# A change to a kernel

A Trainium2 kernel in raw Bass. Each change is traced through the code before it is run; then its result is given, and at the end why.

## The inputs

From the reference program:

~~~python
kernel_name = 'mk_adj_resnorm_d4_adj_r2_d7a6da'
~~~

The reference program's inputs, by name, type and shape:

~~~text
x: float32 [128, 64, 256]
adj: float32 [128, 64, 64]
nodemask: bool [128, 64]
L0_gnn_W_qkv: float32 [256, 1536]
L0_gnn_W_out: float32 [512, 256]
L0_gnn_b_out: float32 [256]
L1_gnn_W: float32 [256, 512]
L2_gnn_W1: float32 [512, 256]
L2_gnn_b1: float32 [512]
L2_gnn_gamma: float32 [512]
L2_gnn_beta: float32 [512]
L2_gnn_W2: float32 [256, 512]
L2_gnn_b2: float32 [256]
L3_gnn_Wqk: float32 [256, 256]
L3_gnn_bqk: float32 [256]
L3_gnn_Wl: float32 [256, 256]
L3_gnn_bl: float32 [256]
L3_gnn_Wr: float32 [256, 256]
L3_gnn_Wd: float32 [256, 1]
L3_gnn_bd: float32 [256]
~~~

## The kernel

This version passes the check below. Parts that the changes do not touch are left out, as marked.

~~~python
from contextlib import ExitStack
import concourse.bass as bass
from concourse import mybir
ALU = mybir.AluOpType
ACT = mybir.ActivationFunctionType
AX = mybir.AxisListType
F32 = mybir.dt.float32
F32R = mybir.dt.float32r
BF16 = mybir.dt.bfloat16
U8 = mybir.dt.uint8
P = 128
N = 64
D = 256
B = 128
# ... lines 15 to 17 left out
T = 4
GRP = B * N // (T * P)
TOK = T * P
C = D // P
HP = H // 2
HC = HID // P
NBIAS = 2 * D
EPS_LN = 1e-5
# ... lines 26 to 83 stand in the diff
    "sum0_ready": 2, "stats0": 4, "mv0": 4, "var0": 2, "rstd0": 2, "x1_ready": 2,
    "turn1_hi": 2, "turn1_lo": 2, "agg_hi": 2, "agg_lo": 2,
    "edge_ready": 1, "deg_ready": 1, "degmax": 1, "rdeg_ready": 1, "meanA_ready": 1, "ht_ready": 1,
    "cntmax": 1, "be_ready": 1, "bht_ready": 1, "dsum": 1, "dsign": 2, "dsafe": 1, "drec": 1, "dn_ready": 1,
    "g_ready": 1, "meanT_ready": 1, "gT_ready": 1,
    "sum1_ready": 2, "stats1": 4, "mv1": 4, "var1": 2, "rstd1": 2, "x2_ready": 2,
    "spread_hi": 2, "spread_lo": 2, "relu_ready": 4, "hT_hi": 4, "hT_lo": 4, "sq_ready": 4, "sqsum": 3, "msq_ready": 1,
# ... lines 91 to 96 left out
def graph_layers(nc, x, x_t, adj, adj_row0, mask_rows, wqkv, w_out, b_out, w_mean_t, w1_t, b1_c, gamma_c, beta_c, w2_t, b2,
                 wqk_t, bqk_c, wl_t, bl, wr_t, wd_r, bd_r, ident_c, ones3_c, mrow_c, out):
    with ExitStack() as ctx:
        def sb(name, shape, dt=F32):
            return ctx.enter_context(nc.sbuf_tensor(name, shape, dt))
        def split(name, shape):
            return [sb(name + "_hi", shape, F32R), sb(name + "_lo", shape, F32R)]
# ... lines 104 to 134 left out
        masks = sb("masks", [4, T * (P + N)], U8)
        mi = sb("mi", [4, T, P], BF16)
        mj = sb("mj", [4, T, N], BF16)
        xTin = sb("xTin", [P, C, TOK])
# ... lines 139 to 145 stand in the diff
        kT = sb("kT", [P, HP, TOK])
        v = sb("v", [P, T, 2, HP, DH])
        prob = sb("prob", [P, T, HP, 2, N])
        smax = sb("smax", [P, T, 2 * HP])
        ssum = sb("ssum", [P, T, 2 * HP])
        srec = sb("srec", [P, T, 2 * HP])
# ... lines 152 to 166 stand in the diff
        dpos = sb("dpos", [P, T])
        dneg = sb("dneg", [P, T])
# ... lines 169 to 195 stand in the diff
        rstd = [sb(f"rstd{i}", [P, T]) for i in range(5)]
        def lent(ap, n, m):
            return ap.rearrange("p (c n) -> p c n", n=m)[:, 0:n, :]
        def flat(ap):
            return ap.rearrange("p t n -> p (t n)")
        raw_q, raw_k, raw_v = r[:, 0:2, :], r[:, 2:4, :], lent(flat(xl[1][:, :, :]), C, HID)
# ... lines 202 to 211 stand in the diff
        weights_in = ctx.enter_context(nc.semaphore("weights_in"))
        qkv_in = [ctx.enter_context(nc.semaphore(f"{n}_weights_in")) for n in "qkv"]
# ... lines 214 to 220 left out
        zero_ready = ctx.enter_context(nc.semaphore("zero_ready"))
        parted = ctx.enter_context(nc.semaphore("parted"))
# ... lines 223 to 229 stand in the diff
        def unit(k):
            return prob[:, k - k % 2:k - k % 2 + 2, :, k % 2, :]
# ... lines 232 to 260 stand in the diff
        x_g = x.rearrange("(g t h) n d -> g (h n) t d", t=T, h=2)
        out_g = out.rearrange("(g t h) n d -> g (h n) t d", t=T, h=2)
        xT_g = x_t.rearrange("(c p) (g n) -> g p c n", p=P, n=TOK)
        adj_g = adj.rearrange("(g t h) n m -> g (h n) t m", t=T, h=2)
        adj_h = adj.rearrange("(g t h) n m -> g h n t m", t=T, h=2)
        mask_g = mask_rows.rearrange("a (g n) -> g a n", n=T * (P + N))
        block = ctx.enter_context(nc.Block())
        @block.sync
        def _(sp):
            sp.dma_start(mcst[:, :], mrow_c).then_inc(early_in, 16)
            sp.dma_start(ident[:, :], ident_c).then_inc(early_in, 16)
            sp.dma_start(onesf, ones3_c).then_inc(early_in, 16)
            def load(n, a, b):
                if n is not None:
                    sp.wait_ge(*count("xT_lo", n, 2, 1))
                    for c in range(C):
                        sp.dma_start(xTin[:, c, :], xT_g[n][:, c, :]).then_inc(SEM["xT_in"], 16)
                if a is not None:
                    sp.wait_ge(*count("mask_rows", a, 2, 1))
                    apart(sp, a)
                    sp.dma_start(masks[:, :], mask_g[a]).then_inc(SEM["mask_in"], 16)
                    sp.wait_ge(*count("mix_sum", a, 1, 1))
                    sp.dma_start(adjA[:, :, :], adj_g[a]).then_inc(SEM["adjA_in"], 16)
# ... lines 284 to 300 stand in the diff
            for i, w in enumerate((raw_q, raw_k, raw_v)):
                sp.dma_start(w, wqkv[i].rearrange("(c k) n -> k c n", k=P)).then_inc(qkv_in[i], 16)
            sp.dma_start(raw_o, w_out.rearrange("(c k) n -> k c n", k=P)).then_inc(wo_in, 16)
            load(1, 0, None)
            matrix(raw_1, w1_t)
            sp.wait_ge(weights_ready, 1)
# ... lines 307 to 309 left out
            sp.wait_ge(weights_ready, 2)
            matrix(raw_lr[:, 0:C, :], wl_t)
            matrix(raw_lr[:, C:2 * C, :], wr_t)
# ... lines 313 to 336 stand in the diff
                pool.wait_ge(*count("x_in", g, 16))
                pool.tensor_tensor(xin[:, :, :], xin[:, :, :],
                                   bout[:, :].rearrange("p (a d) -> p a d", a=1).broadcast_to([P, T, D]),
                                   ALU.add).then_inc(SEM["xb_ready"], 1)
            def inv_root(g, layer, name, lo, hi, k):
# ... lines 342 to 344 left out
                pool.tensor_scalar(var[layer][:, lo:hi], mv[layer][:, lo:hi, 1], EPS_LN, None,
                                   ALU.add).then_inc(SEM[f"var{n}"], 1)
# ... lines 347 to 349 left out
            def graph_a(g, i):
                pool.wait_ge(*count("rdeg_ready", g, 1))
                pool.wait_ge(*count("adjB_in", g, 32))
                pool.wait_ge(*filled("meanT", 0, g, 1))
                pool.tensor_tensor(meanA[:, :, :], adjB[:, :, :],
                                   rdeg[:, :].rearrange("p (t a) -> p t a", a=1).broadcast_to([P, T, P]),
                                   ALU.mult).then_inc(SEM["meanA_ready"], 1)
            def graph_b(g, i):
                pool.wait_ge(*count("be_ready", g, 1))
                pool.wait_ge(*count("ht_ready", g, 1))
                pool.tensor_tensor(bhT[:, :, :], hT0[:, :, :],
                                   be[:, :].rearrange("p (t a) -> p t a", a=1).broadcast_to([P, T, P]),
                                   ALU.mult).then_inc(SEM["bht_ready"], 1)
            def sqsum(g, i):
                pool.wait_ge(*count("sq_ready", g, i + 1))
                if i > 1:
                    pool.wait_ge(*count("sqsum", g, i - 1))
                pool.tensor_tensor(r[:, 0, :], r[:, 0, :], r[:, i, :], ALU.add).then_inc(SEM["sqsum"], 1)
            def mean_h(g, i):
# ... lines 369 to 380 left out
            def gate_argument(g, i):
                pool.wait_ge(*count("sqsum", g, HC - 1))
                pool.tensor_tensor(gate[:, :, :], wd[:, :].rearrange("p (a d) -> p a d", a=1).broadcast_to([P, T, D]),
                                   deg[:, :].rearrange("p (t a) -> p t a", a=1).broadcast_to([P, T, D]),
                                   ALU.mult).then_inc(SEM["z_ready"], 1)
                pool.wait_ge(*count("z_ready", g, 1))
                pool.tensor_tensor(gate[:, :, :], gate[:, :, :],
                                   bd[:, :].rearrange("p (a d) -> p a d", a=1).broadcast_to([P, T, D]),
                                   ALU.add).then_inc(SEM["z_ready"], 1)
            def split_low(g, i):
                for c in range(C):
                    pool.wait_ge(*count("xT_hi", g, c + 1))
                    pool.tensor_tensor(xT[1][:, c, :], xTin[:, c, :], xT[0][:, c, :].bitcast(F32),
                                       ALU.subtract).then_inc(SEM["xT_lo"], 1)
            def soft(g, k):
                u = unit(k)
                pool.wait_ge(*count("rsum_ready", g, k + 1))
                pool.tensor_tensor(rows_of(u), rows_of(u), srec[:, k, :].rearrange("p (h a) -> p h a", a=1)
                                   .broadcast_to([P, 2 * HP, N]), ALU.mult).then_inc(SEM["prob_ready"], 1)
                pool.wait_ge(*count("prob_ready", g, k + 1))
                pool.wait_ge(*count("mix_ready", g, 1))
                t = k - k % 2
                pool.tensor_tensor(u, u, mix[:, t:t + 2, :].rearrange("p t (a n) -> p t a n", a=1)
                                   .broadcast_to([P, 2, HP, N]), ALU.add).then_inc(SEM["attn_ready"], 1)
            steps = {
                "soft": soft, "mask": residual,
                "norm0": lambda g, i: inv_root(g, 0, "0", 2 * i, 2 * i + 2, i),
                "graph_a": graph_a, "graph_b": graph_b, "gate": gate_argument, "split_low": split_low,
                "mean": lambda g, i: inv_root(g, 1, "1", 2 * i, 2 * i + 2, i),
                "hyper": lambda g, i: inv_root(g, 2, "2", 2 * i, 2 * i + 2, i),
# ... lines 411 to 417 stand in the diff
                return ap.rearrange("(a n) -> a n", a=1).broadcast_to([n, ap.shape[0]])
            act.dma_start(gam[:, :], gamma_c).then_inc(bias_in, 16)
            act.dma_start(bet[:, :], beta_c).then_inc(bias_in, 16)
            act.dma_start(b1c[:, :], b1_c).then_inc(bias_in, 16)
            act.dma_start(b2row[:, 0:D], row(b2, 1)).then_inc(bias_in, 16)
            act.dma_start(b2row[:, D:2 * D], row(bl, 1)).then_inc(bias_in, 16)
# ... lines 424 to 430 stand in the diff
                    act.wait_ge(*count("xT_in", g, 32))
                    act.wait_ge(*filled("v", T - 1, g, 1))
                    act.activation(xT[0][:, c, :], xTin[:, c, :], ACT.Copy).then_inc(SEM["xT_hi"], 1)
            def copy_out(g, fill, i, dst, ready, func=ACT.Copy, **kw):
                act.wait_ge(*filled(fill, i, g))
                src = bank_of(fill, i)
                act.activation(dst, src[:, :], func, **kw).then_inc(SEM[ready], 1)
            def mixmat(g, i):
                act.wait_ge(*count("adjA_in", g, 16))
                act.activation(expA[:, :, :], adjA[:, :, :], ACT.Exp, scale=-1.0).then_inc(SEM["expA_ready"], 1)
            def val(g, i):
# ... lines 442 to 446 left out
                ins.then_inc(SEM["v_ready"], 1)
            def shift(g, k):
# ... lines 449 to 451 left out
            def pv(g, i):
                act.wait_ge(*filled("oT", i, g))
# ... lines 454 to 456 left out
            def graph_a(g, i):
# ... lines 458 to 462 left out
            def up(g, i):
# ... lines 464 to 466 left out
            def hid_hi(g, i):
                act.wait_ge(*count("relu_ready", g, i + 1))
                act.activation(hT[0][:, i, :], r[:, i, :], ACT.Copy).then_inc(SEM["hT_hi"], 1)
            def sq(g, i):
                act.wait_ge(*count("hT_lo", g, i + 1))
                act.activation(r[:, i, :], r[:, i, :], ACT.Square).then_inc(SEM["sq_ready"], 1)
            def mean_h(g, i):
                act.wait_ge(*filled("down", i, g))
                act.activation(mean2[:, i:i + 1], bank_of("down", i)[:, D:D + 1], ACT.Square,
                               scale=1.0 / HID).then_inc(SEM["mean2_ready"], 1)
            def hyper(g, i):
# ... lines 478 to 480 left out
            def qk(g, i):
                copy_out(g, "qk", i, qkT[:, i, :], "qk_tanh", ACT.Tanh, scale=0.25, bias=bqk[:, i:i + 1])
            steps = {
# ... lines 484 to 488 left out
                "turn1": lambda g, i: copy_out(g, "turn1", i, x1T[0][:, i, :], "turn1_hi"),
                "agg": lambda g, i: copy_out(g, "agg", i, aggT[0][:, i, :], "agg_hi"),
                "graph_m": lambda g, i: copy_out(g, "meanT", 0, flat(meanT[:, :, :]), "meanT_ready"),
                "graph_d": lambda g, i: copy_out(g, "gT", 0, flat(gT[:, :, :]), "gT_ready"),
                "spread": lambda g, i: copy_out(g, "spread", i, spT[0][:, i, :], "spread_hi"),
                "hid_hi": hid_hi, "sq": sq, "mean_h": mean_h,
                "turn3": lambda g, i: copy_out(g, "turn3", i, xgT[0][:, i, :], "turn3_hi"),
# ... lines 496 to 502 stand in the diff
            def setup(ins):
                done[0] += 1
# ... lines 505 to 539 left out
            def other_weights(i):
                if i == 0:
# ... lines 542 to 544 left out
                    for c in range(HC):
                        dve.tensor_scalar(xl[2][:, c, :], raw_2[:, c, :], bet[:, c:c + 1], None,
                                          ALU.mult).then_inc(setup_dve, 1)
                    done[0] += HC
                    dve.wait_ge(setup_dve, done[0])
# ... lines 550 to 556 stand in the diff
                    split_weight(wqk, raw_qk)
                if i == 2:
                    three_parts([row0p[:, :, k] for k in range(3)], row0, gmat[:, 0, 0:T * GRP],
                                gT[:, 0, 0:T * GRP])
                    dve.wait_ge(t_full, 1)
                    dve.tensor_copy(tbc[:, :], bank[7][:, 0:D]).then_inc(setup_dve, 1)
# ... lines 563 to 574 left out
            def pv(g, i):
# ... lines 576 to 593 left out
            def mask(g, i):
                dve.wait_ge(*count("mask_in", g, 16))
                dve.scalar_tensor_tensor(out=mi[:, :, :], in0=masks[:, 0:T * P].rearrange("p (t n) -> p t n", n=P),
                                         scalar=mcst[:, 0:1], in1=mcst[:, 1:1 + P].rearrange("p (a n) -> p a n", a=1)
                                         .broadcast_to([4, T, P]), op0=ALU.max, op1=ALU.mult)\
                   .then_inc(SEM["mask_rows"], 1)
                dve.tensor_scalar(flat(mj[:, :, :]), masks[:, T * P:T * (P + N)], mcst[:, 0:1], None,
                                  ALU.max).then_inc(SEM["mask_rows"], 1)
# ... lines 602 to 615 stand in the diff
                src = bank_of(fill, k // 2)[:, :].rearrange("p (h n) -> p h n", n=N)
                dve.tensor_reduce(smax[:, k, :], src, AX.X, ALU.max).then_inc(SEM["max_ready"], 1)
                dve.wait_ge(*count("max_ready", g, k + 1))
                dve.tensor_tensor(rows_of(unit(k)), src, wide(smax[:, k, :], N),
                                  ALU.subtract).then_inc(SEM["shift_ready"], 1)
            def soft(g, k):
                dve.wait_ge(*count("exp_ready", g, k + 1))
                dve.tensor_reduce(ssum[:, k, :], rows_of(unit(k)), AX.X, ALU.add).then_inc(SEM["sum_ready"], 1)
                dve.wait_ge(*count("sum_ready", g, k + 1))
                dve.reciprocal(srec[:, k, :], ssum[:, k, :]).then_inc(SEM["rsum_ready"], 1)
            def norm0(g, i):
                lo, hi = 2 * i, 2 * i + 2
                dve.wait_ge(*filled("out0", i, g))
                src = bank_of("out0", i)
                dve.wait_ge(*count("xb_ready", g, 1))
# ... lines 631 to 636 left out
            def scale0(g, i):
# ... lines 638 to 640 left out
            def graph_a(g, i):
                dve.wait_ge(*count("adjB_in", g, 32))
                dve.tensor_scalar(edge[:, :, :], adjB[:, :, :], 0.0, None, ALU.not_equal).then_inc(SEM["edge_ready"], 1)
                dve.tensor_reduce(deg[:, :], adjB[:, :, :], AX.X, ALU.add).then_inc(SEM["deg_ready"], 1)
# ... lines 645 to 648 left out
            def graph_b(g, i):
# ... lines 650 to 652 left out
                dve.tensor_reduce(dsum[:, :], src[:, T:4 * T].rearrange("p (t k) -> p t k", k=3), AX.X,
                                  ALU.add).then_inc(SEM["dsum"], 1)
# ... lines 655 to 666 left out
                dve.tensor_tensor(dn[:, :], drec[:, :], dpos[:, :], ALU.mult).then_inc(SEM["dn_ready"], 1)
            def graph_c(g, i):
# ... lines 669 to 671 left out
                ins = dve.tensor_tensor(gmat[:, :, :], src[:, :].rearrange("p (t n) -> p t n", t=T),
                                        wide(dn[:, :], P), ALU.mult)
                ins.then_inc(SEM["g_ready"], 1)
            def mean(g, i):
                lo, hi = 2 * i, 2 * i + 2
# ... lines 677 to 683 stand in the diff
                dve.wait_ge(*count("sum1_ready", g, i + 1))
                norm(g, 1, xl[1], lo, hi)
            def hid_lo(g, i):
# ... lines 687 to 689 left out
            def stat(g, i):
                dve.wait_ge(*filled("stat", 0, g))
                dve.tensor_scalar(msq[:, :], bank_of("stat", 0)[:, 0:T], 1.0 / HID, EPS_LN, ALU.mult,
                                  ALU.add).then_inc(SEM["msq_ready"], 1)
            def evict(g, i):
                dve.wait_ge(*count("rstd_h", g, i + 1))
                ins = dve.scalar_tensor_tensor(out=yw[:, i, :], in0=bank_of("down", i)[:, 0:D], scalar=rstd[4][:, i:i + 1],
                                               in1=tbc[:, :], op0=ALU.mult, op1=ALU.add)
                ins.then_inc(SEM["down_ready"], 1)
            def qk(g, i):
                dve.wait_ge(*count("qk_tanh", g, i + 1))
                dve.tensor_scalar(qkT[:, i, :], qkT[:, i, :], 1.0, None, ALU.add).then_inc(SEM["qk_ready"], 1)
            def hyper(g, i):
                lo, hi = 2 * i, 2 * i + 2
# ... lines 704 to 709 stand in the diff
                dve.wait_ge(*count("sum2_ready", g, i + 1))
                norm(g, 2, xl[2], lo, hi)
            def gated(g, k):
                scale(g, 2, xl[2], 2 * k, 2 * k + 2, "x3_ready", k)
                dve.wait_ge(*count("x3_ready", g, k + 1))
                dve.wait_ge(*count("gate_ready", g, k + 1))
                dve.scalar_tensor_tensor(out=flat(xg[:, 2 * k:2 * k + 2, :]),
                                         in0=flat(gate[:, 2 * k:2 * k + 2, :]), scalar=1.0,
                                         in1=flat(xl[2][:, 2 * k:2 * k + 2, :]),
                                         op0=ALU.add, op1=ALU.mult).then_inc(SEM["xg_ready"], 1)
# ... lines 720 to 727 stand in the diff
                dve.wait_ge(*count("simsum", g, 1))
                dve.tensor_scalar(simeps[:, :], simsum[:, :], 64e-6, None, ALU.add).then_inc(SEM["simeps"], 1)
# ... lines 730 to 732 left out
                dve.tensor_tensor(smat[:, :, :], sim[:, :, :], wide(simrec[:, :], P), ALU.mult).then_inc(SEM["s_ready"], 1)
            def out3(g, i):
                lo, hi = 2 * i, 2 * i + 2
                dve.wait_ge(*filled("out3", i, g))
# ... lines 737 to 742 left out
            steps = {
                "mask": mask, "mixmat": mixmat, "shift": shift, "soft": soft, "pv": pv, "norm0": norm0,
                "graph_a": graph_a, "graph_b": graph_b, "graph_c": graph_c, "mean": mean, "hyper": hyper,
                "hid_lo": hid_lo, "stat": stat, "evict": evict,
                "qk": qk, "sim": simi, "out3": out3, "gated": gated,
                "scale0": scale0,
                "scale1": lambda g, i: [scale(g, 1, xl[1], 2 * k, 2 * k + 2, "x2_ready", k) for k in range(2)],
                "scale3": lambda g, i: [scale(g, 3, xl[3], 2 * k, 2 * k + 2, "x4_ready", k) for k in range(2)],
                "turn1": low_chunk(x1T, "turn1", "turn1"), "agg": low_chunk(aggT, "agg", "agg"),
# ... lines 752 to 758 stand in the diff
            def product(out_ap, pairs, ready=(), fresh=True, last=True):
                for j, (l, rr) in enumerate(pairs):
# ... lines 761 to 770 left out
            def mixmat(g, i):
                pe.wait_ge(*count("mask_rows", g, 2))
                pe.wait_ge(*emptied("mixmat", 0, g))
# ... lines 774 to 787 left out
            def proj(name, w, g, i):
                if isinstance(g, int) and g == 0 and i == 0:
                    pe.wait_ge(weights_ready, 1 if name == "q" else 2)
                pe.wait_ge(*count("xT_lo", g, 2))
                pe.wait_ge(*emptied(name, i, g))
                dst = bank_of(name, i)
                now_full(product(dst[:, :], [(chunk(w, c, slice(i * P, (i + 1) * P)), chunk(xT, c)) for c in range(C)]), name, i)
            def val(g, i):
                if isinstance(g, int) and g == 0 and i == 0:
                    pe.wait_ge(weights_ready, 3)
                pe.wait_ge(*emptied("v", i, g))
                dst = bank_of("v", i)
                now_full(product(dst[:, :], [(tile_of(xT, c, i), chunk(wv, c)) for c in range(C)]), "v", i)
            def score(g, i):
                pe.wait_ge(*count("q_ready", g, HP))
                pe.wait_ge(*count("k_ready", g, HP))
                pe.wait_ge(*emptied("s_odd", i, g))
                dst = [bank_of("s_even", i), bank_of("s_odd", i)]
                apart(pe, g)
                for e in range(2):
                    for k in range(2):
                        pe.matmul(dst[e][:, k * HP * N:(k + 1) * HP * N], mi[:, 2 * i + k, :],
                                  mj[:, 2 * i + k:2 * i + k + 1, :].broadcast_to([4, HP, N]),
# ... lines 811 to 823 left out
            def turnp(g, i):
                pe.wait_ge(*count("attn_ready", g, i - i % 2 + 2))
                pe.wait_ge(*emptied("pT", i, g))
# ... lines 827 to 831 left out
            def pv(g, i):
                if i % 2:
                    return
                pe.wait_ge(*count("pT_ready", g, i + 2))
                pe.wait_ge(*count("v_ready", g, i + 2))
                for odd in range(2):
                    pe.wait_ge(*emptied("oT", i + odd, g))
# ... lines 839 to 864 left out
            def out0(g, i):
# ... lines 866 to 868 left out
                pe.wait_ge(*count("oT_lo", g, 2 * i + 2))
                pe.wait_ge(*emptied("out0", i, g))
                two_tiles("out0", i, lambda t: [(tile_of(oT, p, t % 2), chunk(wo, p)) for p in range(HP)])
            def turned(name, g, i, src, ready, n):
                pe.wait_ge(*emptied(name, i, g))
# ... lines 874 to 879 left out
            def graph_a(g, i):
                pe.wait_ge(*count("edge_ready", g, 1))
                pe.wait_ge(*emptied("ht", 0, g))
# ... lines 883 to 886 left out
            def graph_b(g, i):
                pe.wait_ge(*count("ht_ready", g, 1))
                pe.wait_ge(*emptied("cnt", 0, g))
# ... lines 890 to 897 left out
            def graph_c(g, i):
                pe.wait_ge(*count("bht_ready", g, 1))
                pe.wait_ge(*emptied("sym", 0, g))
# ... lines 901 to 904 left out
            def graph_m(g, i):
                pe.wait_ge(*count("meanA_ready", g, 1))
                pe.wait_ge(*emptied("meanT", 0, g))
# ... lines 908 to 911 left out
            def graph_d(g, i):
                pe.wait_ge(*count("g_ready", g, 1))
                pe.wait_ge(*emptied("gT", 0, g))
# ... lines 915 to 918 left out
            def gathered(name, g, i, src, mat, halves=None):
                pe.wait_ge(*emptied(name, i, g))
# ... lines 921 to 927 left out
            def agg(g, i):
                pe.wait_ge(*count("meanT_ready", g, 1))
                gathered("agg", g, i, xl[0], meanT)
            def mean(g, i):
# ... lines 932 to 934 left out
                pe.wait_ge(*emptied("mean", i, g))
                two_tiles("mean", i, lambda t: [(tile_of(x1T, c, t), chunk(wm, c)) for c in range(C)]
                          + [(tile_of(aggT, c, t), chunk(wm, C + c)) for c in range(C)],
                          ready=[count("agg_lo", g, c + 1) for c in range(C)])
            def spread(g, i):
                pe.wait_ge(*count("gT_ready", g, 1))
                gathered("spread", g, i, xl[1], gT, "x2_ready")
            def up(g, i):
                if isinstance(g, int) and g == 0 and i == 0:
                    pe.wait_ge(weights_ready, 9)
                pe.wait_ge(*emptied("up", i, g))
# ... lines 946 to 948 left out
            def down(g, i):
                pe.wait_ge(*emptied("down", i, g))
                now_full(product(bank_of("down", i)[:, 0:D + 2], [(tile_of(hT, c, i), chunk(w2, c)) for c in range(HC)],
                                 [count("hT_lo", g, c + 1) for c in range(HC)]), "down", i)
            def stat(g, i):
                pe.wait_ge(*count("sqsum", g, HC - 1))
                pe.wait_ge(*emptied("stat", 0, g))
# ... lines 956 to 960 left out
            def hyper(g, i):
                pe.wait_ge(*count("down_ready", g, 2 * i + 2))
                pe.wait_ge(*emptied("hyper", i, g))
# ... lines 964 to 969 left out
            def qk(g, i):
                pe.wait_ge(*emptied("qk", i, g))
# ... lines 972 to 974 left out
            def simi(g, i):
                pe.wait_ge(*count("qk_ready", g, 2))
                pe.wait_ge(*emptied("sim", 0, g))
# ... lines 978 to 983 left out
            def turn_s(g, i):
                pe.wait_ge(*count("s_ready", g, 1))
                pe.wait_ge(*emptied("turn_s", 0, g))
# ... lines 987 to 990 left out
            def agg3_(g, i):
                pe.wait_ge(*count("sT_ready", g, 1))
                gathered("agg3", g, i, xg, sT)
            def out3(g, i):
                pe.wait_ge(*emptied("out3", i, g))
                two_tiles("out3", i, lambda t: [(tile_of(xgT, c, t), chunk(wlr, C + c)) for c in range(C)]
                          + [(tile_of(agg3, c, t), chunk(wlr, c)) for c in range(C)], D,
                          [count("agg3_lo", g, c + 1) for c in range(C)])
            steps = {
                "mixmat": mixmat, "q": lambda g, i: proj("q", wq, g, i), "k": lambda g, i: proj("k", wk, g, i),
                "v": val, "score": score, "turnp": turnp, "pv": pv, "out0": out0,
                "turn1": lambda g, i: turned("turn1", g, i, xl[0], "x1_ready", 2),
                "graph_a": graph_a, "graph_b": graph_b, "graph_m": graph_m, "graph_c": graph_c, "graph_d": graph_d, "agg": agg,
                "mean": mean, "spread": spread, "up": up,
                "down": down, "stat": stat, "hyper": hyper,
# ... lines 1006 to 1012 stand in the diff
    from concourse import mybir as _mybir
    from concourse.bass_utils import run_bass_kernel_spmd as _run
    a = {k: _np.asarray(v) for k, v in inputs.items()}
# ... lines 1016 to 1038 left out
    for name, arr in arrays.items():
        arr = _np.ascontiguousarray(arr)
        maps[f"in_{name}"] = arr
        args.append(nc.dram_tensor(f"in_{name}", arr.shape, _mybir.dt.from_np(arr.dtype), kind="ExternalInput").ap())
# ... lines 1043 to 1046 left out
~~~

## The check

Each version is built for the chip and then run in the instruction-level simulator with its race detector on. The run must end, and the outputs must be finite and agree with the reference within bounds. A version can fail by a data race, a semaphore race, a deadlock, NaN or inf, wrong values, a read of memory that it has not written, or a refusal by the build. The simulator fills memory that was never written with NaN and refuses most reads of bytes that still belong to an earlier tile. The race detector takes semaphore waits and drains, with what follows from them, as order. Queue order serves between TensorE's matmuls and transposes, except in the row-tile case below; on another engine it does not order a compute instruction's write after an earlier compute instruction's read, whatever the distance. It also counts as data races, when nothing orders them, two engines on one PSUM bank and 32-partition quadrant, reads included; two matmuls from different row tiles of one tiling mode into one bank and quadrant; and two Pool instructions in which different Q7 cores both read or both write the same 16 partitions, the cores being counted from each operand's start partition. A wait on an engine's compute instruction covers its earlier compute instructions. Most reads of SBUF or PSUM bytes last written under another tensor's name are refused, padding included.

## Change 1, to the kernel above

~~~diff
--- before.py
+++ after.py
@@ -26,58 +26,50 @@
 MIX = 0.33
 BIG = 2.0 ** 120
 SCHEDULE = [
-    ("A", "k", 1), ("B", "graph_a", 0), ("C", "scale3", 0), ("B", "turn1", 0), ("A", "mask", 0), ("B", "turn1", 1),
-    ("A", "k", 2), ("B", "graph_b", 0), ("B", "graph_m", 0), ("A", "k", 3), ("B", "agg", 0), ("A", "mixmat", 0),
-    ("B", "agg", 1), ("A", "score", 0), ("A", "shift", 0), ("B", "graph_c", 0), ("A", "shift", 1), ("B", "mean", 0),
-    ("B", "mean", 1), ("B", "graph_d", 0), ("A", "v", 0), ("B", "scale1", 0), ("A", "v", 1), ("A", "soft", 0),
-    ("A", "soft", 1), ("A", "v", 2), ("B", "spread", 0), ("B", "spread", 1), ("A", "v", 3), ("B", "up", 0),
-    ("B", "up", 1), ("B", "hid_hi", 0), ("B", "hid_lo", 0), ("B", "up", 2), ("B", "hid_hi", 1), ("B", "hid_lo", 1),
-    ("B", "up", 3), ("B", "sq", 0), ("B", "hid_hi", 2), ("B", "hid_lo", 2), ("B", "sq", 1), ("B", "sqsum", 1),
-    ("B", "hid_hi", 3), ("B", "hid_lo", 3), ("B", "sq", 2), ("B", "sqsum", 2), ("A", "shift", 2), ("A", "score", 1), ("A", "shift", 3),
-    ("B", "sq", 3), ("B", "sqsum", 3), ("B", "gate", 0), ("A", "soft", 2),
-    ("A", "turnp", 0), ("B", "down", 0), ("B", "down", 1), ("B", "stat", 0), ("B", "mean_h", 0), ("B", "mean_h", 1),
-    ("A", "turnp", 1), ("B", "evict", 0), ("B", "evict", 1), ("A", "soft", 3), ("B", "down", 2), ("B", "down", 3),
-    ("B", "mean_h", 2), ("B", "mean_h", 3), ("B", "evict", 2), ("B", "evict", 3), ("B", "hyper", 0),
-    ("A", "pv", 0), ("A", "pv", 1), ("B", "hyper", 1), ("A", "turnp", 2), ("A", "turnp", 3), ("B", "gated", 0),
-    ("A", "out0", 0), ("B", "gated", 1), ("N", "split_low", 0), ("N", "split", 0), ("A", "pv", 2), ("A", "pv", 3),
-    ("B", "turn3", 0), ("B", "turn3", 1), ("A", "norm0", 0), ("N", "q", 0), ("B", "qk", 0), ("B", "qk", 1),
-    ("A", "out0", 1), ("B", "sim", 0), ("N", "q", 1), ("N", "q", 2), ("B", "turn_s", 0), ("N", "k", 0),
-    ("A", "norm0", 1), ("A", "scale0", 0), ("B", "agg3", 0), ("B", "agg3", 1), ("A", "scale0", 1), ("B", "out3", 0),
-    ("B", "out3", 1), ("N", "q", 3),
+    ("A", "k", 1), ("B", "graph_a", 0), ("B", "turn1", 0), ("A", "mask", 0), ("B", "turn1", 1), ("D", "turn3", 0),
+    ("A", "k", 2), ("D", "turn3", 1), ("B", "graph_b", 0), ("D", "qk", 0), ("B", "graph_m", 0), ("D", "qk", 1),
+    ("A", "k", 3), ("D", "sim", 0), ("B", "agg", 0), ("D", "turn_s", 0), ("B", "graph_c", 0), ("D", "agg3", 0),
+    ("A", "mixmat", 0), ("D", "agg3", 1), ("B", "agg", 1), ("D", "out3", 0), ("A", "score", 0), ("D", "out3", 1),
+    ("A", "shift", 0), ("D", "scale3", 0), ("A", "shift", 1), ("B", "mean", 0), ("B", "mean", 1), ("B", "graph_d", 0),
+    ("A", "v", 0), ("B", "scale1", 0), ("A", "v", 1), ("A", "soft", 0), ("A", "soft", 1), ("A", "v", 2),
+    ("B", "spread", 0), ("B", "spread", 1), ("A", "v", 3), ("B", "up", 0), ("B", "up", 1), ("B", "hid_hi", 0),
+    ("B", "hid_lo", 0), ("B", "up", 2), ("B", "hid_hi", 1), ("B", "hid_lo", 1), ("B", "up", 3), ("B", "sq", 0),
+    ("B", "hid_hi", 2), ("B", "hid_lo", 2), ("B", "sq", 1), ("B", "sqsum", 1), ("B", "hid_hi", 3), ("B", "hid_lo", 3),
+    ("B", "sq", 2), ("B", "sqsum", 2), ("A", "shift", 2), ("A", "score", 1), ("A", "shift", 3), ("B", "sq", 3),
+    ("B", "sqsum", 3), ("B", "gate", 0), ("A", "soft", 2), ("A", "turnp", 0), ("B", "down", 0), ("B", "down", 1),
+    ("B", "stat", 0), ("B", "mean_h", 0), ("B", "mean_h", 1), ("A", "turnp", 1), ("B", "evict", 0), ("B", "evict", 1),
+    ("A", "soft", 3), ("B", "down", 2), ("B", "down", 3), ("B", "mean_h", 2), ("B", "mean_h", 3), ("B", "evict", 2),
+    ("B", "evict", 3), ("B", "hyper", 0), ("A", "pv", 0), ("A", "pv", 1), ("B", "hyper", 1), ("A", "turnp", 2),
+    ("A", "turnp", 3), ("B", "gated", 0), ("A", "out0", 0), ("B", "gated", 1), ("N", "split_low", 0),
+    ("N", "split", 0), ("A", "pv", 2), ("A", "pv", 3), ("A", "norm0", 0), ("N", "q", 0), ("A", "out0", 1),
+    ("N", "q", 1), ("N", "q", 2), ("N", "k", 0), ("A", "norm0", 1), ("A", "scale0", 0), ("A", "scale0", 1),
+    ("N", "q", 3),
 ]
 FILLS = {"graph_a": ["ht"], "graph_b": ["cnt"], "graph_c": ["sym"], "graph_m": ["meanT"], "graph_d": ["gT"],
          "score": ["s_even", "s_odd"], "turnp": ["pT"], "pv": ["oT"],
          "split": [], "split_low": [], "mask": [], "shift": [], "soft": [], "gate": [],
          "gated": [], "norm0": [], "scale0": [], "scale1": [], "scale3": [],
          "hid_hi": [], "hid_lo": [], "sq": [], "sqsum": [], "mean_h": [], "evict": []}
-BANK = {}
-PER_BANK = [0] * 8
+OFFSET = {"N": 0, "A": 1, "B": 2, "D": 3}
+SEQ = [[] for _ in range(8)]
+PLACE = {}
 _turn = {True: 0, False: 4}
-_order = []
 for _s, _n, _i in SCHEDULE:
     for _f in FILLS.get(_n, [_n]):
-        _order.append((_turn[_s != "B"], _s == "N", _f, _i))
-        _turn[_s != "B"] = (_turn[_s != "B"] + 1) % 4 + (4 if _s == "B" else 0)
-for _k in range(8):
-    _here = [x for x in _order if x[0] == _k]
-    assert [x[1] for x in _here] == sorted(x[1] for x in _here)
-    for _, _, _f, _i in sorted(_here, key=lambda x: not x[1]):
-        BANK[(_f, _i)] = (_k, PER_BANK[_k])
-        PER_BANK[_k] += 1
-BEFORE = {}
-for _key, (_b, _c) in BANK.items():
-    _prev = (_c - 1) % PER_BANK[_b]
-    BEFORE[_key] = (_b, next(k for k, v in BANK.items() if v == (_b, _prev)), 1 if _c == 0 else 0)
+        _half = _s in "NA"
+        PLACE[(_f, _i)] = (_turn[_half], len(SEQ[_turn[_half]]))
+        SEQ[_turn[_half]].append((_f, _i, OFFSET[_s]))
+        _turn[_half] = (_turn[_half] + 1) % 4 + (0 if _half else 4)
 READ_OUT = {
-    "mixmat": "mm_ready", "q": "q_ready", "k": "k_ready", "v": "v_ready", "pT": "pT_ready", "oT": "oT_lo",
+    "mixmat": "mix_ready", "q": "q_ready", "k": "k_ready", "v": "v_ready", "pT": "pT_ready", "oT": "oT_lo",
     "out0": "sum0_ready", "turn1": "turn1_lo", "agg": "agg_lo", "mean": "sum1_ready", "ht": "ht_ready",
     "cnt": "dsum", "sym": "g_ready", "meanT": "meanT_ready", "gT": "gT_ready", "spread": "spread_lo",
     "up": "relu_ready", "stat": "msq_ready", "down": "down_ready", "hyper": "sum2_ready", "turn3": "turn3_lo",
     "qk": "qk_tanh", "sim": "sim_ready", "turn_s": "sT_ready", "agg3": "agg3_lo", "out3": "sum3_ready",
 }
 PER = {
-    "xT_in": 32, "x_in": 16, "adjA_in": 16, "adjB_in": 32, "mask_in": 16, "out_done": 32, "xT_hi": 2, "xT_lo": 2, "mask_rows": 2,
-    "xb_ready": 1, "expA_ready": 1, "mm_ready": 1, "mix_sum": 1, "mix_ready": 1,
+    "xT_in": 32, "x_in": 16, "adjA_in": 16, "adjB_in": 32, "adjC_in": 32, "mask_in": 16, "out_done": 32, "xT_hi": 2, "xT_lo": 2, "mask_rows": 2,
+    "xb_ready": 1, "expA_ready": 1, "mix_sum": 1, "mix_ready": 1,
     "q_ready": 4, "k_ready": 4, "v_ready": 4,
     "max_ready": 4, "shift_ready": 4, "exp_ready": 4, "sum_ready": 4, "rsum_ready": 4, "prob_ready": 4,
     "attn_ready": 4, "pT_ready": 4, "oT_hi": 4, "oT_lo": 4,
@@ -139,7 +131,6 @@
         xT = split("xT", [P, C, TOK])
         xin = sb("xin", [P, T, D])
         adjA = sb("adjA", [P, T, N])
-        mm01 = sb("mm01", [P, T, N])
         mix = sb("mix", [P, T, N])
         expA = mix
         qT = sb("qT", [P, HP, TOK])
@@ -152,15 +143,13 @@
         pT = sb("pT", [P, 2, HP, P])
         oT = split("oT", [P, HP, 2 * P])
         adjB = sb("adjB", [P, T, P])
-        edge = sb("edge", [P, T, P], BF16)
         deg = sb("deg", [P, T])
         degm = sb("degm", [P, T])
         rdeg = sb("rdeg", [P, T])
-        meanA = sb("meanA", [P, T, P])
+        meanA = adjB
         meanT = sb("meanT", [P, T, P])
         hT0 = sb("hT0", [P, T, P])
         bhT = sb("bhT", [P, T, P])
-        hTb = sb("hTb", [P, T, P], BF16)
         cntm = sb("cntm", [P, T])
         dsum = sb("dsum", [P, T])
         be = sb("be", [P, T])
@@ -169,27 +158,30 @@
         dsafe = sb("dsafe", [P, T])
         drec = sb("drec", [P, T])
         dn = sb("dn", [P, T])
-        gmat = sb("gmat", [P, T, P])
-        gT = sb("gT", [P, T, P])
+        gmat = hT0
+        gT = meanT
+        def low_half(ap):
+            return ap.rearrange("p t n -> p (t n)")[:, 0:T * P // 2].bitcast(BF16).rearrange("p (t n) -> p t n", t=T)
+        edge, hTb = low_half(meanT[:, :, :]), low_half(bhT[:, :, :])
         hT = split("hT", [P, HC, TOK])
         x1T = part(hT, slice(None), slice(0, C))
         aggT = part(hT, slice(None), slice(C, 2 * C))
-        agg3 = aggT
         spT = split("spT", [P, C, TOK])
-        xgT = spT
         r = sb("r", [P, T, HID])
         qkT = r[:, 0:C, :]
         yw = sb("yw", [P, T, D])
+        xgT = split("xgT", [P, C, TOK])
+        agg3 = spT
         gate = r[:, C:2 * C, :].rearrange("p a (b d) -> p (a b) d", d=D)
         xg = yw
-        sim = hT0
-        smat = sim
+        adjC = sb("adjC", [P, T, P])
+        sim = smat = adjC
         sT = bhT
         simsum = sb("simsum", [P, T])
         simeps = sb("simeps", [P, T])
         simrec = sb("simrec", [P, T])
         xl = [sb(f"x{i + 1}", [P, T, D]) for i in range(3)]
-        xl.append(xl[1])
+        xl.append(xl[2])
         stats = [sb(f"stats{i}", [P, T, 6]) for i in range(4)]
         mv = [sb(f"mv{i}", [P, T, 2]) for i in range(4)]
         var = [sb(f"var{i}", [P, T]) for i in range(5)]
@@ -202,10 +194,10 @@
         raw_o, raw_m, raw_1 = xl[2][:, :, :], yw[:, :, :], lent(flat(xl[0][:, :, :]), C, HID)
         raw_2, raw_lr = lent(flat(raw_q), HC, D), lent(flat(raw_k), HC, D)
         raw_qk = lent(flat(hT0[:, :, :]), C, D)
-        b2row = flat(meanA[0:1, :, :])
+        b2row = flat(bhT[0:1, :, :])
         onesq = meanT[:, 1, :]
         onesf, row0 = meanT[:, 2, :], meanT[:, 3, 0:T * GRP]
-        rem = [flat(gmat[0:1, :, :]), flat(gT[0:1, :, :])]
+        rem = [flat(xl[1][0:1, 0:2, :]), flat(xl[1][0:1, 2:4, :])]
         bank = [ctx.enter_context(nc.psum_tensor(f"bank{i}", [P, 512], F32)) for i in range(8)]
         SEM = {n: ctx.enter_context(nc.semaphore(n)) for n in PER}
         full = [ctx.enter_context(nc.semaphore(f"bank{i}_full")) for i in range(8)]
@@ -223,7 +215,7 @@
         setup_dve = ctx.enter_context(nc.semaphore("setup_dve"))
         def count(sem, g, k, back=0):
             n = g * PER[sem] + (k - back * PER[sem])
-            return (zero_ready, 5) if isinstance(n, int) and n <= 0 else (SEM[sem], n)
+            return (zero_ready, 6) if isinstance(n, int) and n <= 0 else (SEM[sem], n)
         def apart(eng, g):
             if not isinstance(g, int):
                 eng.sem_inc(parted, 1)
@@ -232,29 +224,44 @@
         def rows_of(ap):
             return ap.rearrange("p t h n -> p (t h) n")
         def bank_of(fill, i):
-            return bank[BANK[(fill, i)][0]]
+            return bank[PLACE[(fill, i)][0]]
         def filled(fill, i, g, back=0):
-            b, c = BANK[(fill, i)]
-            n = g * PER_BANK[b] + (c + 1 - back * PER_BANK[b])
-            return (zero_ready, 5) if isinstance(n, int) and n <= 0 else (full[b], n)
+            b, at = PLACE[(fill, i)]
+            own = SEQ[b][at][2]
+            ahead = [own - off + (at >= k) for k, (_, _, off) in enumerate(SEQ[b])]
+            if not isinstance(g, int):
+                return full[b], g * len(ahead) + (sum(ahead) - back * len(ahead))
+            if g < back:
+                return zero_ready, 6
+            return full[b], sum(min(max(g - back + x, 0), GRP) for x in ahead)
         def emptied(fill, i, g):
-            b, (f, j), back = BEFORE[(fill, i)]
+            b, at = PLACE[(fill, i)]
+            own, back = SEQ[b][at][2], 0
+            while True:
+                at, back = (at - 1, back) if at else (len(SEQ[b]) - 1, back + 1)
+                f, j, off = SEQ[b][at]
+                if not isinstance(g, int) or 0 <= g + own - off - back < GRP:
+                    break
+                if g + own - back < 0:
+                    return zero_ready, 6
+            back += off - own
             if f in ("s_even", "s_odd"):
                 return count("shift_ready", g, 2 * j + 1 + (f == "s_odd"), back)
             return count(READ_OUT[f], g, j + 1, back)
         def now_full(ins, fill, i):
-            ins.then_inc(full[BANK[(fill, i)][0]], 1)
+            ins.then_inc(full[PLACE[(fill, i)][0]], 1)
         def rounds(eng, body):
             body(0, None, None, None)
             body(1, 0, None, None)
             body(2, 1, 0, None)
-            with eng.Fori(1, GRP - 2) as g:
+            body(3, 2, 1, 0)
+            with eng.Fori(2, GRP - 2) as g:
                 body(g + 2, g + 1, g, g - 1)
             body(None, GRP - 1, GRP - 2, GRP - 3)
             body(None, None, GRP - 1, GRP - 2)
             body(None, None, None, GRP - 1)
-        def run(steps, n, a, b, c):
-            group = {"N": n, "A": a, "B": b, "C": c}
+        def run(steps, n, a, b, d):
+            group = {"N": n, "A": a, "B": b, "D": d}
             for stream, name, i in SCHEDULE:
                 if group[stream] is not None and name in steps:
                     steps[name](group[stream], i)
@@ -284,17 +291,20 @@
                     sp.wait_ge(*count("sum0_ready", a, 2, 1))
                     sp.dma_start(xin[:, :, :], x_g[a]).then_inc(SEM["x_in"], 16)
                 if b is not None:
-                    sp.wait_ge(*count("meanA_ready", b, 1, 1))
-                    sp.wait_ge(*count("sim_ready", b, 1, 1))
+                    sp.wait_ge(*count("meanT_ready", b, 1, 1))
                     if isinstance(b, int) and b == 0:
-                        sp.wait_ge(zero_ready, 1)
+                        sp.wait_ge(zero_ready, 2)
                     for h in range(2):
                         sp.dma_start(adjB[h * N:(h + 1) * N, :, h * N:(h + 1) * N],
                                      adj_h[b, h]).then_inc(SEM["adjB_in"], 16)
-            def store(b):
+            def last(d):
+                sp.wait_ge(*count("sT_ready", d, 1, 1))
+                for h in range(2):
+                    sp.dma_start(adjC[h * N:(h + 1) * N, :, h * N:(h + 1) * N], adj_h[d, h]).then_inc(SEM["adjC_in"], 16)
+            def store(d):
                 for i in range(2):
-                    sp.wait_ge(*count("x4_ready", b, i + 1))
-                    sp.dma_start(out_g[b][:, 2 * i:2 * i + 2, :], xl[3][:, 2 * i:2 * i + 2, :]).then_inc(SEM["out_done"], 16)
+                    sp.wait_ge(*count("x4_ready", d, i + 1))
+                    sp.dma_start(out_g[d][:, 2 * i:2 * i + 2, :], xl[3][:, 2 * i:2 * i + 2, :]).then_inc(SEM["out_done"], 16)
             load(0, None, None)
             def matrix(dst, src):
                 sp.dma_start(dst, src.rearrange("(c k) n -> k c n", k=P)).then_inc(weights_in, 16)
@@ -313,24 +323,32 @@
             sp.dma_start(bqk[:, :], bqk_c).then_inc(weights_in, 16)
             sp.dma_start(row0, adj_row0).then_inc(weights_in, 16)
             load(2, 1, 0)
-            with sp.Fori(1, GRP - 2) as g:
+            last(0)
+            load(3, 2, 1)
+            store(0)
+            with sp.Fori(2, GRP - 2) as g:
+                last(g - 1)
                 load(g + 2, g + 1, g)
                 store(g - 1)
+            last(GRP - 3)
             load(None, GRP - 1, GRP - 2)
             store(GRP - 3)
+            last(GRP - 2)
             load(None, None, GRP - 1)
             store(GRP - 2)
+            last(GRP - 1)
             store(GRP - 1)
             sp.wait_ge(*count("out_done", GRP - 1, 32))
         @block.gpsimd
         def _(pool):
             pool.memset(adjB[:, :, :], 0.0).then_inc(zero_ready, 1)
+            pool.memset(adjC[:, :, :], 0.0).then_inc(zero_ready, 1)
             pool.memset(onesq[:, :], 1.0).then_inc(ones_ready, 1)
             pool.memset(negh[:, :], -0.5).then_inc(zero_ready, 1)
             pool.memset(bias3[:, :], 0.0).then_inc(zero_ready, 1)
             pool.memset(onescol[:, :], 1.0).then_inc(zero_ready, 1)
             pool.memset(one[:, :], 1.0).then_inc(zero_ready, 1)
-            pool.wait_ge(zero_ready, 5)
+            pool.wait_ge(zero_ready, 6)
             def residual(g, i):
                 if isinstance(g, int) and g == 0:
                     pool.wait_ge(bias_in, 16 * 8)
@@ -411,7 +429,7 @@
                 "out3": lambda g, i: inv_root(g, 3, "3", 2 * i, 2 * i + 2, i),
                 "sqsum": sqsum, "mean_h": mean_h,
             }
-            rounds(pool, lambda n, a, b, c: run(steps, n, a, b, c))
+            rounds(pool, lambda n, a, b, d: run(steps, n, a, b, d))
         @block.scalar
         def _(act):
             def row(ap, n=P):
@@ -424,7 +442,7 @@
             act.dma_start(bout[:, :], row(b_out)).then_inc(bias_in, 16)
             act.dma_start(wd[:, :], row(wd_r)).then_inc(bias_in, 16)
             act.dma_start(bd[:, :], row(bd_r)).then_inc(bias_in, 16)
-            act.wait_ge(zero_ready, 5)
+            act.wait_ge(zero_ready, 6)
             act.activation(warm[:, :], negh[:, :], ACT.Exp)
             def split(g, i):
                 for c in range(C):
@@ -496,7 +514,7 @@
                 "turn_s": lambda g, i: copy_out(g, "turn_s", 0, flat(sT[:, :, :]), "sT_ready"),
                 "agg3": lambda g, i: copy_out(g, "agg3", i, agg3[0][:, i, :], "agg3_hi"),
             }
-            rounds(act, lambda n, a, b, c: run(steps, n, a, b, c))
+            rounds(act, lambda n, a, b, d: run(steps, n, a, b, d))
         @block.vector
         def _(dve):
             done = [0]
@@ -550,7 +568,7 @@
                     for c in range(HC):
                         dve.tensor_scalar(raw_2[:, c, :], raw_2[:, c, :], gam[:, c:c + 1], None,
                                           ALU.mult).then_inc(w2_scaled, 1)
-                    dve.wait_ge(zero_ready, 5)
+                    dve.wait_ge(zero_ready, 6)
                     bias_parts(b2row, 0, 2 * D)
                 if i == 1:
                     split_weight(wm, raw_m)
@@ -602,14 +620,13 @@
             def mixmat(g, i):
                 dve.wait_ge(*filled("mixmat", 0, g))
                 src = bank_of("mixmat", 0)
-                ins = dve.tensor_scalar(flat(mm01[:, :, :]), src[:, 0:T * N], 1.0 / BIG, 1.0, ALU.mult, ALU.add)
-                ins.then_inc(SEM["mm_ready"], 1)
                 dve.wait_ge(*count("expA_ready", g, 1))
                 dve.wait_ge(*count("adjA_in", g, 16))
                 dve.tensor_tensor(mix[:, :, :], expA[:, :, :], adjA[:, :, :], ALU.add).then_inc(SEM["mix_sum"], 1)
-                dve.wait_ge(*count("mm_ready", g, 1))
                 dve.wait_ge(*count("mix_sum", g, 1))
-                dve.tensor_tensor(mix[:, :, :], mix[:, :, :], mm01[:, :, :], ALU.mult).then_inc(SEM["mix_ready"], 1)
+                ins = dve.scalar_tensor_tensor(out=flat(mix[:, :, :]), in0=src[:, 0:T * N], scalar=-0.5 * BIG,
+                                               in1=flat(mix[:, :, :]), op0=ALU.is_ge, op1=ALU.mult)
+                ins.then_inc(SEM["mix_ready"], 1)
             def shift(g, k):
                 fill = "s_odd" if k % 2 else "s_even"
                 dve.wait_ge(*filled(fill, k // 2, g))
@@ -677,7 +694,6 @@
                 dve.wait_ge(*filled("mean", i, g))
                 src = bank_of("mean", i)
                 dve.wait_ge(*count("x1_ready", g, 2))
-                dve.wait_ge(*count("out_done", g, 32, 1))
                 ins = dve.scalar_tensor_tensor(out=flat(xl[1][:, lo:hi, :]), in0=src[:, :], scalar=0.0,
                                                in1=flat(xl[0][:, lo:hi, :]), op0=ALU.max, op1=ALU.add)
                 ins.then_inc(SEM["sum1_ready"], 1)
@@ -704,6 +720,7 @@
                 dve.wait_ge(*filled("hyper", i, g))
                 src = bank_of("hyper", i)
                 dve.wait_ge(*count("x2_ready", g, 2))
+                dve.wait_ge(*count("out_done", g, 32, 1))
                 ins = dve.scalar_tensor_tensor(out=flat(xl[2][:, lo:hi, :]), in0=flat(xl[1][:, lo:hi, :]), scalar=2.0,
                                                in1=src[:, :], op0=ALU.mult, op1=ALU.add)
                 ins.then_inc(SEM["sum2_ready"], 1)
@@ -720,8 +737,8 @@
             def simi(g, i):
                 dve.wait_ge(*filled("sim", 0, g))
                 src = bank_of("sim", 0)
-                dve.wait_ge(*count("adjB_in", g, 32))
-                ins = dve.tensor_tensor(flat(sim[:, :, :]), src[:, :], flat(adjB[:, :, :]), ALU.mult)
+                dve.wait_ge(*count("adjC_in", g, 32))
+                ins = dve.tensor_tensor(flat(sim[:, :, :]), src[:, :], flat(adjC[:, :, :]), ALU.mult)
                 ins.then_inc(SEM["sim_ready"], 1)
                 dve.wait_ge(*count("sim_ready", g, 1))
                 dve.tensor_reduce(simsum[:, :], sim[:, :, :], AX.X, ALU.add).then_inc(SEM["simsum"], 1)
@@ -752,7 +769,7 @@
                 "spread": low_chunk(spT, "spread", "spread"),
                 "turn3": low_chunk(xgT, "turn3", "turn3"), "agg3": low_chunk(agg3, "agg3", "agg3"),
             }
-            rounds(dve, lambda n, a, b, c: run(steps, n, a, b, c))
+            rounds(dve, lambda n, a, b, d: run(steps, n, a, b, d))
         @block.tensor
         def _(pe):
             pe.wait_ge(setup_dve, 2)
@@ -1006,7 +1023,7 @@
                 "turn3": lambda g, i: turned("turn3", g, i, xg, "xg_ready", 2),
                 "qk": qk, "sim": simi, "turn_s": turn_s, "agg3": agg3_, "out3": out3,
             }
-            rounds(pe, lambda n, a, b, c: run(steps, n, a, b, c))
+            rounds(pe, lambda n, a, b, d: run(steps, n, a, b, d))
 def kernel(**inputs):
     import numpy as _np
     import concourse.bacc as _bacc
~~~

### Trace

1. Hunks in order.
- SCHEDULE: the tail of stream B (turn3, qk, sim, turn_s, agg3, out3, scale3) becomes stream D, one round later, interleaved with the next group's B head.
- Bank tables become SEQ/PLACE with OFFSET; PER gains adjC_in and loses mm_ready.
- Buffers: mm01 removed; meanA = adjB, gmat = hT0, gT = meanT; edge and hTb are bf16 views of the low halves of meanT and bhT; xgT gets its own split pair, agg3 = spT, adjC is new, sim = smat = adjC; sT = bhT stays as a context line; xl[3] = xl[2].
- b2row moves to bhT and rem to xl[1].
- zero_ready total goes 5 to 6; filled/emptied are rewritten; rounds get a fourth group.
- sync: adjB wait changed, new last(d), store(d).
- gpsimd: extra adjC memset.
- vector: mixmat fused, out_done wait moved from mean to hyper, simi reads adjC.

2. Rounds. GRP = 128*64/512 = 16. Trips are body(0,-,-,-), (1,0,-,-), (2,1,0,-), (3,2,1,0), then g = 2..13 as (g+2, g+1, g, g-1), then (-,15,14,13), (-,-,15,14), (-,-,-,15). Each group therefore passes N, A, B, D in successive rounds. With 12 loop trips every stream reaches group 15, so the trip count is consistent.

3. filled. A fill at position `at` with offset own sees another entry with offset off on group g+own-off in the same round, completed g+own-off+(at>=k) times; `ahead` states exactly that. The clamp to 0..16 covers prologue and epilogue. For g = 0, back = 1, it falls to zero_ready 6. Pool increments zero_ready six times (adjB, adjC, negh, bias3, onescol, one), so 6 is reachable.

4. Banks of B and D. The B/D half starts at 4 and steps (4,5,6,7). In schedule order: ht 4, turn1/0 5, turn1/1 6, turn3/0 7, turn3/1 4, cnt 5, qk0 6, meanT 7, qk1 4, sim 5, agg0 6, turn_s 7, sym 4, agg3/0 5. So `emptied("turn_s", 0, g)` resolves to meanT_ready of the B group of that round, and sym on bank 4 resolves to qk_tanh. These are usable guards for PSUM itself.

5. adjB as meanA. Pool writes in place after rdeg_ready; that comes from DVE after the edge and deg reads of adjB, and a wait on an engine's compute instruction covers its earlier compute instructions. The next DMA waits `count("meanT_ready", b, 1, 1)`, which follows PE's read of meanA. Off-diagonal blocks stay 0 times rdeg. Ordered.

6. edge in meanT. Does DVE's edge write for g+1 overtake PE's spread(g) read of gT? The DMA's own wait, for meanT_ready(g), does not order it. But DVE executed the spread low_chunk for g in the previous round, after spread_hi, which ACT raised after filled("spread"). Both chunks of spread are thereby complete. ACT's meanT copy waits the meanT fill, later on PE than graph_a and graph_b; MATMULs complete in program order according to the Trainium skill's TensorE page. That closes the suspicion.

7. gmat in hT0. DVE's gmat write follows filled sym, after PE's reads; pool's read of hT0 precedes bht_ready, which PE's graph_c awaited. ACT's next hT0 write follows a later ht fill, behind graph_d on PE. Ordered.

8. adjC. last(d) waits sT_ready of d-1, after PE's turn_s read of smat. For d = 0 it is zero_ready 6, after the memset. simi waits adjC_in; off-diagonal stays 0.

9. bhT as sT, with D now inside B's round. Who uses bhT within round (3,2,1,0), B = 1, D = 0? ACT writes hTb (graph_a, group 1). Pool writes the whole of bhT:
`pool.tensor_tensor(bhT[:, :, :], hT0[:, :, :], ...).then_inc(SEM["bht_ready"], 1)`, after be_ready and ht_ready. PE's graph_c begins with `pe.wait_ge(*count("bht_ready", g, 1))`; its matmul lines are left out, yet that wait is for nothing but bhT. ACT writes the same tensor in D: `copy_out(g, "turn_s", 0, flat(sT[:, :, :]), "sT_ready")`, and PE's agg3 reads sT.

10. Order of these in SCHEDULE: `("B", "graph_b", 0)`, graph_m, sim, agg 0, `("D", "turn_s", 0), ("B", "graph_c", 0), ("D", "agg3", 0)`. On PE, turn_s comes before graph_c. ACT's copy waits only `filled("turn_s", i, g)`, bank 7, which PE raises before it even reaches graph_c. So ACT may overwrite bhT with group 0's S transpose while PE has yet to read group 1's bhT.

11. Is there another path? Does ACT's copy follow pool's bhT write? Its fill needs s_ready (DVE, simi) and meanT_ready (bank 7). meanT_ready leads back to meanA_ready, which pool raises in graph_a, before graph_b. DVE raises be_ready before simi, but that starts pool's write and does not await its end. bht_ready is waited only in PE's graph_c in the printed code, after turn_s. So ACT's sT write and pool's bhT write are unordered also (write against write). The reverse order fails too: if pool lands last, agg3 reads bhT as sT. PE's agg3 waits sT_ready, which does not repair graph_c's earlier read.

12. In the old schedule sim and turn_s sat at B's end, after graph_c of the same group, so the alias held there. With the shift it is live in every round where B and D are both present: body(3,2,1,0) through body(-,-,15,14).

13. Remaining places.
- agg3 = spT: PE's up reads ended a round earlier, and spread(g) comes after out3 on PE; ordered.
- yw as xg: evict follows down, behind agg3 on PE.
- xl[2] as xl[3]: hyper waits out_done of g-1, stored in the same round after x4_ready; sync's loads wait on earlier rounds or on steps that do not need that store, so no cycle appears.
- qkT in r: up's fill follows sim on PE.
- The fused mixmat has one PSUM input and one SBUF input on DVE, legal, and mask_sum order is kept by mix_sum.
- SBUF: added 2048 + 8192 bytes, removed 1024+1024+2048+1024+2048+2048 = 9216, growth 1024; the total cannot be formed.
- rem in xl[1] shares bytes with raw_v; the setup lines that decide it are left out.

14. Weighing. The sT/bhT conflict is present on every schedule, because no printed wait orders ACT's write with pool's write or PE's read. Wrong values would also follow, but the race detector meets the unordered accesses first. No deadlock was found: PE's waits are raised by steps earlier in the schedule, graph_a's `edge_ready` by DVE in the same step. The forecast is a data race on bhT in the first round with B = 1 and D = 0.

Verdict before the run: it fails with a data race (chance of passing: 6 in 100).

### Result

The version failed with a data race.

~~~text
RaceCondition: Single-core race (core 0)
WRITE(bhT) without proper synchronization with prior op READ(bhT) which is PE instruction #847, but this WRITE is only synchronized with PE instructions through #846.
Prior Instruction I-4144 :  PE Matmult wait:S[qk_tanh]>=2 out=[dt.float32@bank4_set:[[512, 128], [1, 128]]] in=[dt.float32@bhT_set:[[512, 128], [1, 128]], dt.float32@hT0_set:[[512, 128], [1, 128]]] start_tensor_calc=True stop_tensor_calc=True tile_size=(128, 128) tile_position=(0, 0) 
Current Instruction I-1113 : ACT Activation wait:S[bank7_full]>=9 out=[dt.float32@bhT_set:[[512, 128], [1, 512]]] in=[dt.float32@bank7_set:[[512, 128], [1, 512]], 0, 1, 0] func=ActivationFunctionType.Copy  update:S[sT_ready]++1
~~~

## Trying a fix

Steps 9 to 11 found it: PE instruction #847, waiting qk_tanh>=2, is graph_c's read of bhT; I-1113 is ACT's turn_s copy into sT, ordered only through #846 by bank7_full>=9. A repair must put graph_c before turn_s on PE; swapping them costs no SBUF.

~~~diff
--- before.py
+++ after.py
@@ -29,5 +29,5 @@
     ("A", "k", 1), ("B", "graph_a", 0), ("B", "turn1", 0), ("A", "mask", 0), ("B", "turn1", 1), ("D", "turn3", 0),
     ("A", "k", 2), ("D", "turn3", 1), ("B", "graph_b", 0), ("D", "qk", 0), ("B", "graph_m", 0), ("D", "qk", 1),
-    ("A", "k", 3), ("D", "sim", 0), ("B", "agg", 0), ("D", "turn_s", 0), ("B", "graph_c", 0), ("D", "agg3", 0),
+    ("A", "k", 3), ("D", "sim", 0), ("B", "agg", 0), ("B", "graph_c", 0), ("D", "turn_s", 0), ("D", "agg3", 0),
     ("A", "mixmat", 0), ("D", "agg3", 1), ("B", "agg", 1), ("D", "out3", 0), ("A", "score", 0), ("D", "out3", 1),
     ("A", "shift", 0), ("D", "scale3", 0), ("A", "shift", 1), ("B", "mean", 0), ("B", "mean", 1), ("B", "graph_d", 0),
~~~

The turn_s fill now follows graph_c on PE, and graph_c awaited bht_ready, so ACT's copy is ordered after both PE's read and Pool's write of bhT. The next ht fill follows agg3, which protects sT. The tables move sym to bank 7 behind meanT_ready and turn_s to bank 4 behind qk_tanh; neither wait closes a cycle. The remaining risk is another alias fault that the first race hid, in lines left out, so a pass is likely but not certain. Chance of passing: 80 in 100.

The patched version passed the check.

The pass confirms that the swap ends the race; the patched version was not run on a chip. It cures by real order and keeps stream D; turn_s now waits behind graph_c on PE. That the next ht fill protects sT rests on the left-out lines of graph_a. "A repair must put graph_c before turn_s on PE" is too strong: a buffer of its own for sT would also end the sharing, if SBUF has room. By the printed code, a wait on ACT for the sym fill of the B group in the same round, placed before the turn_s copy, would order the accesses too; neither was run.

## Why change 1 failed

The rule is the check's: a write must be ordered after an earlier read on another engine. ACT's copy is ordered only by its fill, so that fill has to come after PE's last read of the old value. Before the change graph_c stood ahead of turn_s within one B stream.

A chip could be harmed as well: the Trainium skill's overview says that engines run in parallel and that unsynchronised access to one memory is a real hazard.

The trace in hindsight. The forecast was right. Steps 9 and 10 decided it, and step 14 names the kind of failure.

Step 1 is wrong in two details that do not bear on the verdict. The rounds already carried four groups, as `body(0, None, None, None)` and the old `lambda n, a, b, c` show; stream C became D, and the new line is the peeled round `body(3, 2, 1, 0)`. Likewise `scale3` was in stream C, already one round after B, so only turn3 to out3 left stream B. In step 13 "mask_sum" names nothing in the code; the value kept in order by `mix_sum` is mix.

Step 14 says that the conflict is "present on every schedule". That holds for every timing of changed code, but not for every order of `SCHEDULE`: step 12 itself excepts the old order, and the patched version passes with the same alias and a new order alone.

Step 11's second conflict, Pool's bhT write against ACT's sT write, is not in the message. The patched version orders that pair too, since graph_c's `bht_ready` wait now precedes turn_s on PE.

Steps 6, 7 and 9 rest partly on left-out bodies of graph_a, graph_c and graph_d; the message confirms only that a sym matmul reads bhT and hT0.

To carry over. When a schedule change interleaves two groups that share an aliased buffer, check that the write of the new value is ordered after the last read of the old one, by a fill that comes later on the reading engine or by any other wait that covers that read.
